# A change to a kernel

A Trainium2 kernel in raw Bass. Each change is traced through the code before it is run; then its result is given, and at the end why.

## The inputs

From the reference program:

~~~python
kernel_name = 'mk_seq_postln_d1_jaxref_r8_5fa99a'
_drawn_inputs = setup_inputs
def setup_inputs(seed: int=0):
    np.random.seed(seed)
    _w = jnp.asarray
    def _L0_attn_setup():
        import jax, jax.numpy as jnp
        import numpy as np
        from jax import lax
        D_MODEL, D_STATE, D_CONV, EXPAND = (128, 16, 4, 2)
        D_INNER = EXPAND * D_MODEL
        B, L = (2, 256)
        key = jax.random.key(seed)
        ks = jax.random.split(key, 8)
        s_in = 1.0 / np.sqrt(D_MODEL)
        s_xp = 1.0 / np.sqrt(D_INNER)
        x = jax.random.normal(ks[0], (B, L, D_MODEL), dtype=jnp.float32)
        W_in = jax.random.uniform(ks[1], (2 * D_INNER, D_MODEL), minval=-s_in, maxval=s_in)
        conv_w = jax.random.uniform(ks[2], (D_INNER, 1, D_CONV), minval=-0.5, maxval=0.5)
        conv_b = jax.random.uniform(ks[3], (D_INNER,), minval=-0.5, maxval=0.5)
        W_xproj = jax.random.uniform(ks[4], (1 + 2 * D_STATE, D_INNER), minval=-s_xp, maxval=s_xp)
        W_dt = jax.random.uniform(ks[5], (D_INNER, 1), minval=-1.0, maxval=1.0)
        b_dt = jax.random.uniform(ks[6], (D_INNER,), minval=-1.0, maxval=1.0)
        A_log = jnp.log(jnp.broadcast_to(jnp.arange(1, D_STATE + 1, dtype=jnp.float32), (D_INNER, D_STATE)))
        D = jnp.ones((D_INNER,), dtype=jnp.float32)
        W_out = jax.random.uniform(ks[7], (D_MODEL, D_INNER), minval=-s_xp, maxval=s_xp)
        return {'x': x, 'W_in': W_in, 'conv_w': conv_w, 'conv_b': conv_b, 'W_xproj': W_xproj, 'W_dt': W_dt, 'b_dt': b_dt, 'A_log': A_log, 'D': D, 'W_out': W_out}
    _L0_attn_in = _L0_attn_setup()
    def _L0_ffn_setup():
        import jax, jax.numpy as jnp
        import numpy as np
        D_MODEL = 128
        HIDDEN = 512
        N_EXPERTS = 8
        TOP_K = 2
        key = jax.random.key(seed)
        k_x, k_r, k_w1, k_w2 = jax.random.split(key, 4)
        x = jax.random.normal(k_x, (2, 128, D_MODEL), dtype=jnp.float32)
        Wr = jax.random.normal(k_r, (D_MODEL, N_EXPERTS), dtype=jnp.float32) * 0.02
        W1 = jax.random.normal(k_w1, (N_EXPERTS, D_MODEL, HIDDEN), dtype=jnp.float32) * 0.02
        W2 = jax.random.normal(k_w2, (N_EXPERTS, HIDDEN, D_MODEL), dtype=jnp.float32) * 0.02
        return {'x': x, 'Wr': Wr, 'W1': W1, 'W2': W2}
    _L0_ffn_in = _L0_ffn_setup()
    _d = {'L0_attn_x': _L0_attn_in['x'], 'L0_attn_W_in': _L0_attn_in['W_in'], 'L0_attn_conv_w': _L0_attn_in['conv_w'], 'L0_attn_conv_b': _L0_attn_in['conv_b'], 'L0_attn_W_xproj': _L0_attn_in['W_xproj'], 'L0_attn_W_dt': _L0_attn_in['W_dt'], 'L0_attn_b_dt': _L0_attn_in['b_dt'], 'L0_attn_A_log': _L0_attn_in['A_log'], 'L0_attn_D': _L0_attn_in['D'], 'L0_attn_W_out': _L0_attn_in['W_out'], 'L0_ffn_Wr': _L0_ffn_in['Wr'], 'L0_ffn_W1': _L0_ffn_in['W1'], 'L0_ffn_W2': _L0_ffn_in['W2']}
    _x0 = _d['L0_attn_x']
    _d['L0_attn_x'] = jax.random.normal(jax.random.fold_in(jax.random.key(seed), 1), (8, 512, 128), dtype=_x0.dtype)
    del _x0
    return _d
def setup_inputs(seed=0):
    import zlib
    import numpy as np
    out = dict(_drawn_inputs(seed))
    spreads = {'L0_attn_D': (1.0, 0.6)}
    factors = {'L0_attn_W_xproj': 8.0, 'L0_attn_W_dt': 8.0, 'L0_attn_b_dt': 8.0, 'L0_attn_A_log': 8.0}
    for name, (base, spread) in spreads.items():
        noise = np.random.default_rng([zlib.crc32(name.encode()), seed]).standard_normal(out[name].shape)
        drawn = base * np.exp(spread * noise) if base else spread * noise
        out[name] = jnp.asarray(drawn.astype(out[name].dtype))
    for name, factor in factors.items():
        out[name] = (out[name] * factor).astype(out[name].dtype)
    return out
~~~

## The kernel

This version passes the check below. Parts that the changes do not touch are left out, as marked.

~~~python
import concourse.bass as bass
from concourse import mybir
from contextlib import ExitStack
F32 = mybir.dt.float32
BF16 = mybir.dt.bfloat16
ALU = mybir.AluOpType
ACT = mybir.ActivationFunctionType
P = 128
B, L, DM = 8, 512, 128
DI, NS, KC = 256, 16, 4
NH = DI // P
TT = L // P
NT = B * TT
EPS = 1e-5
NE, HID = 8, 512
HC = HID // P
RING = 8
NSL = -(-(NT + NE - 1) // RING) * RING
YLAG = 5
BLEAD = 2
PE_CONV0 = 11
PE_CONV1 = 0
PE_DT = 4
PE_BC = 5
PE_OUT = 10
PE_Z0 = 7
PE_Z1 = 10
ACT_Z1 = 11
ACT_CONV0 = 15
ACT_CONV1 = 5
ACT_SILUZ = 5
ACT_DT = 8
ACT_EXP = 8
ACT_BC = 8
ACT_SQ = 9
ACT_SQ3 = 10
ACT_MID = 12
ACT_NORM = 3
ACT_Z0 = 11
DVE_GATE = 3
DVE_LOG = 7
DVE_DELTA = 11
DVE_REST = 8
DVE_LOW = 11
DVE_RES = 11
DVE_STAT = 12
DVE_SHIFT = 15
POOL_NORM = 12
POOL_U = 11
TURN = 24
LAST_CHOOSE = 6
LAST_RANK = 7
LAST_OUT = 7
LAST_RES = 8
LAST_STAT = 8
LAST_SHIFT = 10
LAST_NORM = 8
STAGE = 4
XW = DM + 2
NTOK = NT * P
GT = 4
NG = NT // GT
PARTS = ((0, (B - 2) * TT), ((B - 2) * TT, NT))
EG = PARTS[0][1] // GT
LOG_PQ = [(1.0093576036046876, 1.1060657414085027), (-0.08225355201896584, 3.257478545131043),
          (-1.42473938465796, 2.7021118179052617), (-2.321691391327299, 0.43240818485899907)]
LOG_C = 0.005232626352594947
class Batch:
    def __init__(self, pair, base):
        self.pair, self.base = pair, base
        self.n = 2 * pair + base
        self.turn = pair + base // 2
        self.par = base % 2
        self.first = isinstance(pair, int) and self.n == 0
        self.before_last = isinstance(pair, int) and self.n == B - 2
        self.has_two_before = not (isinstance(pair, int) and self.n < 2)
        self.has_two_more = not (isinstance(pair, int) and self.n > B - 3)
    def step(self, d):
        return Batch(self.pair, self.base + d)
    def unit(self, s):
        return self.n * NS + s
class Tile:
    def __init__(self, ring, base):
        self.n = RING * ring + base
        self.const = isinstance(self.n, int)
        self.k, self.turn = base % RING, ring + base // RING
        self.s = base % STAGE
        self.sturn = RING // STAGE * ring + base // STAGE
def wait(eng, sem, value):
    if isinstance(value, int) and value <= 0:
        return
    eng.wait_ge(sem, value)
def build(nc, x, xT, winN, winzT, conv_w, conv_b, wxT, w_dt, b_dt, a_log, d_skip, woutT, wr, w1, w2, out):
    ctx = ExitStack()
    with ctx:
        def sb(name, shape, dt=F32):
            return ctx.enter_context(nc.sbuf_tensor(name, shape, dt))
        def pb(name, shape, dt=F32):
            return ctx.enter_context(nc.psum_tensor(name, shape, dt))
        def sem(name):
            return ctx.enter_context(nc.semaphore(name))
# ... lines 102 to 109 left out
        A = sb("A", [P, NH, NS])
# ... lines 111 to 147 left out
        csb = sb("csb", [P, NB4, L])
        x1 = sb("x1", [P, NT, XW])
        w1_sb = hs[:, :, :, :].rearrange("p b h t -> p (b h t)")
        w2_sb = hc[:, :, :, :].rearrange("p b h t -> p (b h t)")
        hid = da[:, 0:2, :, :].rearrange("p b h t -> p (b h) t")
        hidT = da[:, 2:4, :, :].rearrange("p b h t -> p (b h) t")
        room = sq[:, :, :, :].rearrange("p a h t -> p (a h t)")
        rows_at, turned_at, res_at = 0, RING * XW, RING * XW + STAGE * P
        xs_sb = room[:, rows_at:turned_at].rearrange("p (i c) -> p i c", c=XW)
        xsT = room[:, turned_at:res_at].rearrange("p (i c) -> p i c", c=P)
        res = room[:, res_at:res_at + STAGE * DM].rearrange("p (i c) -> p i c", c=DM)
        xflat = x1[:, :, :].rearrange("p t c -> p (t c)")
        xTs = x1[:, :, :].rearrange("p (b t) c -> p b (t c)", b=B)
        XS = TT * XW
        wr_sb = sb("wr_sb", [P, NE])
        zero = sb("zero", [P, XW])
        tri = sb("tri", [P, P], BF16)
        ones = sb("ones", [P, P], BF16)
        x1T = sb("x1T", [P, 2, GT * P])
        key8 = sb("key8", [P, NT, NE])
        lgt = sb("lgt", [P, NT, NE])
        m1 = sb("m1", [P, NT])
        m2 = sb("m2", [P, NT])
        kmax = sb("kmax", [P, NT])
        key = sb("key", [P, NT, NE])
        hot = sb("hot", [P, NT, NE])
        hotb = [sb(f"hotb{i}", [P, NE, b - a], BF16) for i, (a, b) in enumerate(PARTS)]
        restl = sb("restl", [P, NT, NE])
        carry = [sb(f"carry{i}", [P, NE, b - a]) for i, (a, b) in enumerate(PARTS)]
        upto = [sb(f"upto{i}", [P, NE, b - a]) for i, (a, b) in enumerate(PARTS)]
# ... lines 178 to 180 left out
        ends = sb("ends", [P, 2, NE])
        first_rows = sb("first_rows", [P, NE])
        room_rows = sb("room_rows", [P, NE])
        after = sb("after", [P, NE])
        jump = sb("jump", [P, NE])
        over = sb("over", [P, NE, PARTS[1][1] - PARTS[1][0]])
        start = sb("start", [P, NE])
        slotf = sb("slotf", [P, NT])
        slot = sb("slot", [P, NT], mybir.dt.uint32)
        tno = sb("tno", [1, NSL, 2 * NE])
        past = sb("past", [1, NSL, 2 * NE])
        share = sb("share", [1, NSL, 2 * NE])
        expf = sb("expf", [1, NSL])
        exps = sb("exps", [1, NSL], mybir.dt.int32)
        wtop = sb("wtop", [P, NT])
        st2 = sb("st2", [P, STAGE, 6])
        mv2 = sb("mv2", [P, STAGE, 2])
        ve2 = sb("ve2", [P, STAGE])
        rs2 = sb("rs2", [P, STAGE])
        num = sb("num", [P, STAGE], mybir.dt.uint32)
        toki = sb("toki", [P, NT], mybir.dt.int32)
        ones_f = sb("ones_f", [P, NE])
        trif = sb("trif", [P, P])
        iot = sb("iot", [P, NT, NE], mybir.dt.int32)
        tnoi = sb("tnoi", [1, NSL, 2 * NE], mybir.dt.int32)
        c_d = nc.dram_tensor("C_rows", (2, NS, L), F32, kind="Internal").ap()
        xs_d = nc.dram_tensor("sorted_tokens", (NSL * P, XW), F32, kind="Internal").ap()
        BU = [pb(f"BU{i}", [P, NH, L]) for i in range(2)]
        CB = pb("CB", [P, L])
        b_bank = lambda s: BU[s % NB4 // 2][:, s % 2, :]
        Y = pb("Y", [P, NH, L])
        PJ = pb("PJ", [P, L])
        s_wc = sem("conv_weights_in")
        s_w = sem("weights_in")
        s_id = sem("ident_made")
        s_pick = sem("pick_made")
        s_shift = sem("shifts_ready")
        s_rows = sem("rows_made")
        s_diag = sem("diag_made")
# ... lines 220 to 259 left out
        s_x1 = sem("x1_ready")
        s_out = [sem(f"stored{i}") for i in range(STAGE)]
        s_we = sem("expert_weights_in")
        s_zc = sem("zero_cleared")
        s_zs = sem("zero_made")
        s_zf = sem("sorted_tokens_cleared")
        s_carry = sem("carry_ones")
        s_lgt = sem("logits_copied")
# ... lines 268 to 280 left out
        s_sc = sem("tokens_sorted")
        s_xs = [sem(f"sorted_tile_in{i}") for i in range(RING)]
        s_tx = sem("sorted_tile_transposed")
        s_txc = sem("sorted_tile_copied")
# ... lines 285 to 296 left out
        block = ctx.enter_context(nc.Block())
        def sequences(eng, body, last):
            body(Batch(0, 0))
            body(Batch(0, 1))
            with eng.Fori(1, B // 2 - 1) as pair:
                body(Batch(pair, 0))
                body(Batch(pair, 1))
            body(Batch(0, B - 2))
            last(Batch(0, B - 1))
        def sorted_tiles(eng, step):
            for i in range(RING):
                step(lambda d, i=i: Tile(0, i + d))
            with eng.Fori(1, NSL // RING - 1) as ring:
                for i in range(RING):
                    step(lambda d, i=i: Tile(ring, i + d))
            for i in range(RING):
                step(lambda d, i=i: Tile(NSL // RING - 1, i + d))
        @block.sync
        def _(sp):
            for dst, src in ((cw[:, :, :], conv_w), (win_nat[:, :, :], winN)):
                sp.dma_start(dst, src).then_inc(s_wc, 16)
            sp.dma_start(xTs[:, 0, KC - 1:KC - 1 + L], xT[:, 0, :]).then_inc(s_xT[0], 16)
            for dst, src in ((cb[:, :], conv_b), (wx[:, :, :], wxT), (wdt[:, :], w_dt), (bdt[:, :], b_dt),
                             (alog[:, :, :], a_log), (winz[:, :], winzT), (dsk[:, :], d_skip),
                             (wout[:, :, :], woutT), (wr_sb[:, :], wr)):
                sp.dma_start(dst, src).then_inc(s_w, 16)
            sp.dma_start(xTs[:, 1:, KC - 1:KC - 1 + L], xT[:, 1:, :]).then_inc(s_xT[1], 16)
            sp.wait_ge(s_zs, 1)
            sp.dma_start(xs_d.rearrange("(j p) c -> p j c", p=P),
                         zero[:, :].unsqueeze(1).to_broadcast([P, NSL, XW])).then_inc(s_zf, 16)
            def load_tokens(b):
                sp.dma_start(xtok[:, b.par, :, :], x[:, bass.ds(b.n * TT, TT), :]).then_inc(s_xt[b.par], 16)
            def c_out(b):
                sp.wait_ge(s_cr, b.n + 1)
                sp.dma_start(c_d[b.par], crow[NS:2 * NS, b.par, :]).then_inc(s_cd, 16)
            def spread_c(b, s):
                if s == 0:
                    sp.wait_ge(s_cd, 16 * (b.n + 1))
                if s % 2 == 1:
                    wait(sp, s_hc, b.unit(s) - NB4 + 2)
                sp.dma_start(csb[:, s % NB4, :],
                             c_d[b.par, s:s + 1, :].to_broadcast([P, L])).then_inc(s_C[s % NB4], 16)
            load_tokens(Batch(0, 0))
            c_out(Batch(0, 0))
            def body(b):
                for s in range(NS):
                    if s == 12 and not b.first:
                        sp.wait_ge(s_oa, b.n)
                    spread_c(b, s)
                    if s == 12:
                        load_tokens(b.step(1))
                    if s == 14:
                        c_out(b.step(1))
            def last_body(b):
                for s in range(NS):
                    spread_c(b, s)
            sequences(sp, body, last_body)
            sp.wait_ge(s_hc, B * NS)
            sp.dma_start(w1_sb.rearrange("p (e h) -> p e h", e=NE), w1).then_inc(s_we, 16)
            sp.wait_ge(s_y, B * NS * NH)
            sp.dma_start(w2_sb.rearrange("p (e k c) -> p e k c", e=NE, k=HC), w2).then_inc(s_we, 16)
            def load_tile(j):
                wait(sp, s_r2, j.n - RING + 1)
                wait(sp, s_num, j.n - RING + 1)
                sp.dma_start(xs_sb[:, j.k, :], xs_d[bass.ds(j.n * P, P), :]).then_inc(s_xs[j.k], 16)
            sp.wait_ge(s_sc, 16 * NT)
            for j in range(RING):
                load_tile(Tile(0, j))
            def step(tile):
                j = tile(RING)
                if not j.const or j.n < NSL:
                    load_tile(j)
            sorted_tiles(sp, step)
        @block.tensor
        def _(pe):
            pe.wait_ge(s_wc, 32)
            for h in range(NH):
                pe.wait_ge(s_diag, (h + 1) * KC)
                for k in range(KC):
                    last = nc.tensor.matmul((PJ, CB)[h][:, k * P:(k + 1) * P], win_nat[:, h, :], diagw[:, h, k, :],
                                            start=True, stop=True)
                last.then_inc(s_wcp, 1)
            pe.wait_ge(s_prep, 1)
            def conv(b, h, taps=range(KC), bank=PJ):
                if 0 in taps:
                    if b.first:
                        pe.wait_ge(s_wcc, h + 1)
                    if h == 0:
                        if b.first:
                            pe.wait_ge(s_xT[0], 16)
                        elif isinstance(b.n, int) and b.n == 1:
                            pe.wait_ge(s_xT[1], 16)
                        wait(pe, s_zr, 2 * b.n)
                    elif not b.first:
                        pe.wait_ge(s_cx, 2 * b.n + 1)
                for k in taps:
                    last = nc.tensor.matmul(bank[:, :], wconv[:, h, k, :], xflat[:, bass.ds(b.n * XS + k, L)],
                                            start=(k == 0), stop=(k == KC - 1))
                if KC - 1 in taps:
                    last.then_inc(s_conv, 1)
            def dt(b):
                pe.wait_ge(s_xc, b.n + 1)
                for h in range(NH):
                    last = nc.tensor.matmul(PJ[:, :], wdtb[:, h, :], xc[:, b.par, h, :],
                                            start=(h == 0), stop=(h == NH - 1))
                last.then_inc(s_dt, 1)
            def bc(b):
                pe.wait_ge(s_xc, b.n + 1)
                wait(pe, s_rest, b.n)
                wait(pe, s_cr, b.n)
                wait(pe, s_oa, b.n - 2)
                for h in range(NH):
                    last = nc.tensor.matmul(CB[0:96, :], wbc[:, h, :, :].rearrange("p a s -> p (a s)"),
                                            xc[:, b.par, h, :], start=(h == 0), stop=(h == NH - 1))
                last.then_inc(s_bc, 1)
            def z(b, h):
                if h == 0:
                    pe.wait_ge(s_dtu, 4 * (b.n + 1))
                else:
                    pe.wait_ge(s_zr, 2 * b.n + 1)
                nc.tensor.matmul(PJ[:, :], winz[:, h * P:(h + 1) * P], xflat[:, bass.ds(b.n * XS + KC - 1, L)],
                                 start=True, stop=True).then_inc(s_z, 1)
            def out_proj(b, bank, tiles=range(TT)):
                if 0 in tiles:
                    pe.wait_ge(s_yg, b.n + 1)
                for j in tiles:
                    for h in range(NH):
                        last = nc.tensor.matmul(bank[:, j * P:(j + 1) * P], yg[:, h, j * P:(j + 1) * P],
                                                wout[:, h, :], start=(h == 0), stop=(h == NH - 1))
                if TT - 1 in tiles:
                    last.then_inc(s_o, 1)
            def spread_b(b, s):
                if s == 0:
                    pe.wait_ge(s_lo, b.n + 1)
                wait(pe, s_ub, b.unit(s) - NB4 + 1)
                nc.tensor.matmul(b_bank(s), pick[:, s, :], parts[:, b.par, :],
                                 start=True, stop=True).then_inc(s_B, 1)
# ... lines 434 to 440 left out
            first = Batch(0, 0)
            conv(first, 0)
            conv(first, 1, bank=BU[0][:, 0, :])
            pe.wait_ge(s_prep, 3)
            pe.wait_ge(s_w, 144)
            dt(first)
            bc(first)
            pe.wait_ge(s_prep, 5)
            z(first, 0)
            pe.wait_ge(s_pick, 1)
            for s in range(BLEAD):
                spread_b(first, s)
            z(first, 1)
            conv(first.step(1), 0)
            def half_slot(b, s, h, more):
                if h == 0 and s + BLEAD < NS:
                    spread_b(b, s + BLEAD)
                elif h == 0 and more:
                    spread_b(b.step(1), s + BLEAD - NS)
                if s >= YLAG:
                    y_sum(b, s - YLAG, h)
                elif not b.first:
                    y_sum(b.step(-1), s - YLAG + NS, h)
            def early_routing(step):
                g, stage = divmod(step, 3)
                if 0 <= g < EG and stage == 0:
                    if g == 0:
                        pe.wait_ge(s_zr, 2 * B)
                    turn_tokens(g, PJ)
                if 0 <= g < EG and stage == 2:
                    if g == 0:
                        pe.wait_ge(s_oa, B - 2)
                    logits(g)
            def body(b):
                nb = b.step(1)
                for s in range(NS):
                    for h in range(NH):
                        half_slot(b, s, h, True)
                        if b.before_last:
                            early_routing(2 * s + h - TURN)
                        if s in (PE_CONV1, PE_CONV1 + 1):
                            conv(nb, 1, [2 * (s - PE_CONV1) + h])
                        if s in (PE_CONV0, PE_CONV0 + 1) and b.has_two_more:
                            conv(b.step(2), 0, [2 * (s - PE_CONV0) + h])
                        if s == PE_DT and h == 1:
                            dt(nb)
                        if s == PE_BC and h == 1:
                            bc(nb)
                        if s in (PE_OUT, PE_OUT + 1) and not b.first:
                            if s == PE_OUT and h == 0:
                                pe.wait_ge(s_rest, b.n + 2)
                                pe.wait_ge(s_cr, b.n + 2)
                            out_proj(b.step(-1), CB, [2 * (s - PE_OUT) + h])
                        if s == PE_Z0 and h == 1:
                            z(nb, 0)
                        if s == PE_Z1 and h == 1:
                            z(nb, 1)
            def last_body(b):
                for s in range(NS):
                    for h in range(NH):
                        half_slot(b, s, h, False)
                        if s in (LAST_OUT, LAST_OUT + 1):
                            if s == LAST_OUT and h == 0:
                                pe.wait_ge(s_lgt, 1)
                            out_proj(b.step(-1), CB, [2 * (s - LAST_OUT) + h])
                        early_routing(2 * (NS + s) + h - TURN)
                        if s == LAST_RANK and h == 1:
                            ranks(0, PJ)
                for s in range(NS - YLAG, NS):
                    for h in range(NH):
                        y_sum(b, s, h)
                pe.wait_ge(s_ub, B * NS)
                pe.wait_ge(s_oa, B - 1)
                turn_tokens(EG, BU[0][:, 0, :])
                pe.wait_ge(s_slot, 1)
                out_proj(b, PJ)
                logits(EG)
# ... lines 518 to 542 left out
            def tile_in(j):
                pe.wait_ge(s_xs[j.k], 16 * (j.turn + 1))
                wait(pe, s_txc, j.n)
                nc.tensor.transpose(CB[:, 0:P], xs_sb[:, j.k, 0:DM], ident[:, :]).then_inc(s_tx, 1)
            def expert(j):
                return pe.value_load(exps[0:1, bass.ds(j.n, 1)], min_val=0, max_val=NE - 1)
# ... lines 549 to 570 left out
            def step(tile):
                j = tile(0)
                if not j.const or j.n + 2 < NSL:
                    tile_in(tile(2))
                if not j.const or j.n + 1 < NSL:
                    up(tile(1))
                turn_hidden(j)
                if not j.const or j.n >= 1:
                    down(tile(-1))
# ... lines 580 to 587 left out
        def _(act):
# ... lines 589 to 597 left out
            def copy_conv(b, h, bank=PJ):
                act.wait_ge(s_conv, 2 * b.n + h + 1)
                nc.scalar.activation(cx[:, h, :], bank[:, :], ACT.Identity, bias=cb[:, h:h + 1]).then_inc(s_cx, 1)
            def silu_x(b):
                act.wait_ge(s_cx, 2 * b.n + 2)
                wait(act, s_y, ((b.n - 2) * NS + 1) * NH)
                nc.scalar.activation(xc[:, b.par, :, :], cx[:, :, :], ACT.Silu).then_inc(s_xc, 1)
            def silu_z(b):
                act.wait_ge(s_zr, 2 * b.n + 2)
                wait(act, s_yg, b.n - 1)
                nc.scalar.activation(sz[:, b.par, :, :], zraw[:, :, :], ACT.Silu).then_inc(s_sz, 1)
            def softplus_in(b):
                act.wait_ge(s_dt, b.n + 1)
                wait(act, s_dl, b.n)
                for h in range(NH):
                    nc.scalar.activation(ex[:, h, :], PJ[:, :], ACT.Abs, scale=wdt[:, h:h + 1],
                                         bias=bdt[:, h:h + 1]).then_inc(s_dtu, 1)
                    nc.scalar.activation(relu[:, h, :], PJ[:, :], ACT.Relu, scale=wdt[:, h:h + 1],
                                         bias=bdt[:, h:h + 1]).then_inc(s_dtu, 1)
            def softplus_exp(b):
                act.wait_ge(s_dtu, 4 * (b.n + 1))
                nc.scalar.activation(ex[:, :, :], ex[:, :, :], ACT.Exp, scale=-1.0).then_inc(s_e, 1)
            def square(b, i):
                act.wait_ge(s_e, b.n + 1)
                nc.scalar.activation(sq[:, i, :, :], ex[:, :, :], ACT.Square, bias=logp[:, i:i + 1]).then_inc(s_sq, 1)
            def bc_high(b):
                act.wait_ge(s_bc, b.n + 1)
                wait(act, s_B, (b.n - 1) * NS)
                nc.scalar.copy(parts[:, b.par, :], CB[0:96, :]).then_inc(s_hi, 1)
            def bc_mid(b):
                act.wait_ge(s_rest, b.n + 1)
                nc.scalar.copy(parts[32:64, b.par, :], rest[32:64, :]).then_inc(s_mid, 1)
                wait(act, s_lo, b.n)
                nc.scalar.copy(mid[64:96, :], rest[64:96, :]).then_inc(s_mid, 1)
            def copy_z(b, h):
                act.wait_ge(s_z, 2 * b.n + h + 1)
                wait(act, s_sz, b.n)
                nc.scalar.copy(zraw[:, h, :], PJ[:, :]).then_inc(s_zr, 1)
            def decay(b, s):
                n = b.unit(s)
                if s == 0:
                    act.wait_ge(s_dl, b.n + 1)
                wait(act, s_h, n - NB4 + 1)
                for h in range(NH):
                    nc.scalar.activation(da[:, s % NB4, h, 1:], delta[:, b.par, h, 1:], ACT.Exp,
                                         scale=A[:, h, s:s + 1]).then_inc(s_a, 1)
            def c_rows(b):
                act.wait_ge(s_bc, b.n + 1)
                for i in range(NB4):
                    wait(act, s_C[i], 16 * (NS // NB4) * (b.n - 1))
                nc.scalar.copy(crow[:, b.par, :], CB[0:2 * NS, :]).then_inc(s_cr, 1)
            def normalize(b):
                act.wait_ge(s_shift, b.n + 1)
                for j in range(TT):
                    nc.scalar.activation(x1[:, bass.ds(b.n * TT + j, 1), 0:DM].rearrange("p a c -> p (a c)"),
                                         rs[:, j, :], ACT.Identity, bias=shifts[:, j:j + 1],
                                         scale=rstd[:, j:j + 1]).then_inc(s_x1, 1)
# ... lines 655 to 660 left out
            square(first, 0)
            bc_high(first)
            c_rows(first)
            square(first, 1)
            square(first, 2)
            bc_mid(first)
            square(first, 3)
            copy_z(first, 0)
            def body(b):
                nb = b.step(1)
                for s in range(NS):
                    decay(b, s)
                    if s == ACT_CONV1:
                        copy_conv(nb, 1)
                        silu_x(nb)
                    if s == ACT_SILUZ:
                        silu_z(b)
                    if s == ACT_DT:
                        softplus_in(nb)
                    if s == ACT_EXP:
                        softplus_exp(nb)
                        square(nb, 0)
                    if s == ACT_BC:
                        bc_high(nb)
                        c_rows(nb)
                    if s == ACT_SQ:
                        square(nb, 1)
                        square(nb, 2)
                    if s == ACT_SQ3:
                        square(nb, 3)
                    if s == ACT_MID:
                        bc_mid(nb)
                    if s == ACT_NORM and b.has_two_before:
                        normalize(b.step(-2))
                    if b.first and s == 1:
                        copy_z(b, 1)
                    if b.first and s == 2:
                        copy_conv(nb, 0)
                    if s == ACT_Z0:
                        copy_z(nb, 0)
                    if s == ACT_Z1:
                        copy_z(nb, 1)
                    if b.before_last:
                        early_copies(s)
                    if s == ACT_CONV0 and b.has_two_more:
                        copy_conv(b.step(2), 0)
            def early_copies(unit):
                for g in range(EG):
                    if unit == (TURN + 3 * g) // 2 + 2:
                        copy_turned(g, PJ)
            def copy_turned(g, bank):
                act.wait_ge(s_xTp, g + 1)
                wait(act, s_lo8, g - 1)
                nc.scalar.copy(x1T[:, g % 2, :], bank[:, :]).then_inc(s_xTc, 1)
            def exp_difference(part):
                a, e = PARTS[part]
                act.wait_ge(s_dd, part + 1)
                nc.scalar.activation(wtop[:, a:e], m2[:, a:e], ACT.Exp).then_inc(s_ed, 1)
            def last_body(b):
                for s in range(NS):
                    decay(b, s)
                    if s == ACT_SILUZ:
                        silu_z(b)
                    if s == ACT_NORM:
                        normalize(b.step(-2))
                    early_copies(NS + s)
                    if s == NS - 1:
                        exp_difference(0)
                normalize(b.step(-1))
# ... lines 730 to 734 left out
            def copy_tile(j):
                act.wait_ge(s_tx, j.n + 1)
                wait(act, s_m1, j.n - STAGE + 1)
                nc.scalar.copy(xsT[:, j.s, :], CB[:, 0:P]).then_inc(s_txc, 1)
            def gelu(j):
                act.wait_ge(s_m1, j.n + 1)
                wait(act, s_th, j.n - STAGE + 1)
                nc.scalar.activation(hid[:, j.s, :], BU[0][:, j.k % 2, :], ACT.Gelu).then_inc(s_ge, 1)
            def step(tile):
                j = tile(0)
                if not j.const or j.n + 2 < NSL:
                    copy_tile(tile(2))
                if not j.const or j.n + 1 < NSL:
                    gelu(tile(1))
            copy_tile(Tile(0, 0))
            copy_tile(Tile(0, 1))
            gelu(Tile(0, 0))
            sorted_tiles(act, step)
        @block.vector
        def _(dve):
# ... lines 755 to 767 left out
            last.then_inc(s_prep, 1)
            nc.vector.tensor_copy(wdtb[:, :, :], wx[:, :, 0:1].to_broadcast([P, NH, P])).then_inc(s_prep, 1)
            for h in range(NH):
                nc.vector.tensor_scalar(diagd[:, h, :], ident[:, :], dsk[:, h:h + 1], None, ALU.mult).then_inc(s_prep, 1)
            dve.wait_ge(s_rows, 5)
            nc.vector.tensor_copy(pick[:, :, :], rows[0:96, 0:NS].unsqueeze(2).to_broadcast([96, NS, P])).then_inc(s_pick, 1)
            dve.wait_ge(s_iot, 5)
            nc.vector.memset(ones[:, :], 1.0).then_inc(s_tri, 1)
# ... lines 776 to 787 left out
            def bc_rest(b):
                dve.wait_ge(s_hi, b.n + 1)
                dve.wait_ge(s_cr, b.n + 1)
                wait(dve, s_mid, 2 * b.n)
                nc.vector.tensor_tensor(rest[:, :], CB[0:96, :], parts[:, b.par, :], ALU.subtract).then_inc(s_rest, 1)
            def bc_low(b):
                dve.wait_ge(s_mid, 2 * b.n + 2)
                nc.vector.tensor_tensor(parts[64:96, b.par, :], rest[64:96, :], mid[64:96, :],
                                        ALU.subtract).then_inc(s_lo, 1)
            def log_step(b, i):
                dve.wait_ge(s_sq, 4 * b.n + i + 1)
                if i:
                    dve.wait_ge(s_lg, 4 * b.n + i)
                before = ex[:, :, :] if i == 0 else sq[:, i - 1, :, :]
                nc.vector.scalar_tensor_tensor(sq[:, i, :, :], sq[:, i, :, :], LOG_PQ[i][1], before,
                                               ALU.add, ALU.mult).then_inc(s_lg, 1)
            def make_delta(b):
                dve.wait_ge(s_lg, 4 * b.n + 4)
                wait(dve, s_a, (b.n - 1) * NS * NH)
                nc.vector.scalar_tensor_tensor(delta[:, b.par, :, :], sq[:, 3, :, :], LOG_C, relu[:, :, :],
                                               ALU.mult, ALU.add).then_inc(s_dl, 1)
            def make_ub(b, s):
# ... lines 810 to 813 left out
                wait(dve, s_hc, n - NB4 + 1)
                nc.vector.tensor_tensor(hs[:, s % NB4, :, :], b_bank(s).unsqueeze(1).to_broadcast([P, NH, L]),
                                        u[:, b.par, :, :], ALU.mult).then_inc(s_ub, 1)
            def scan(b, s):
# ... lines 818 to 823 left out
            def unit(b, s, more):
                if s + 1 < NS:
                    make_ub(b, s + 1)
                elif more:
                    make_ub(b.step(1), 0)
                scan(b, s)
            def gate(b):
                dve.wait_ge(s_y, (b.n + 1) * NS * NH)
                dve.wait_ge(s_sz, b.n + 1)
                wait(dve, s_o, b.n)
                nc.vector.tensor_tensor(yg[:, :, :], Y[:, :, :], sz[:, b.par, :, :], ALU.mult).then_inc(s_yg, 1)
            def add_residual(b, bank=CB):
                dve.wait_ge(s_o, b.n + 1)
                dve.wait_ge(s_xt[b.par], 16 * (b.turn + 1))
                wait(dve, s_x1, TT * b.n)
                nc.vector.tensor_tensor(rs[:, :, :].rearrange("p j c -> p (j c)"), bank[:, :],
                                        xtok[:, b.par, :, :].rearrange("p j c -> p (j c)"),
                                        ALU.add).then_inc(s_oa, 1)
# ... lines 842 to 859 left out
            first = Batch(0, 0)
            log_step(first, 0)
            bc_rest(first)
            log_step(first, 1)
            log_step(first, 2)
            bc_low(first)
            log_step(first, 3)
            make_delta(first)
            dve.wait_ge(s_dl, 1)
            nc.vector.tensor_tensor(u[:, 0, :, :], delta[:, 0, :, :], xc[:, 0, :, :], ALU.mult).then_inc(s_u, 1)
            make_ub(first, 0)
            def body(b):
                nb = b.step(1)
                post = not b.first
                for s in range(NS):
                    unit(b, s, True)
                    if s == DVE_GATE and post:
                        gate(b.step(-1))
                    if DVE_LOG <= s < DVE_LOG + 4:
                        log_step(nb, s - DVE_LOG)
                    if s == DVE_REST:
                        bc_rest(nb)
                    if s == DVE_LOW:
                        bc_low(nb)
                    if s == DVE_DELTA:
                        make_delta(nb)
                    if s == DVE_RES and post:
                        add_residual(b.step(-1))
                    if s == DVE_STAT and post:
                        stats(b.step(-1))
                        mean_var(b.step(-1))
                    if s == DVE_SHIFT and post:
                        shift(b.step(-1))
            steps = [0]
            def link(ins):
                steps[0] += 1
                ins.then_inc(s_rt, 1)
                dve.wait_ge(s_rt, steps[0])
            AX = mybir.AxisListType.X
            def token_numbers():
                dve.wait_ge(s_z, 2 * B)
                nc.vector.tensor_copy(x1[:, :, DM + 1:DM + 2], toki[:, :].unsqueeze(2)).then_inc(s_tok, 1)
            def choose(part):
                a, e = PARTS[part]
                n = e - a
                def per_tile(v):
                    return v.unsqueeze(2).to_broadcast([P, n, NE])
                lg, k, ht = lgt[:, a:e, :], key[:, a:e, :], hot[:, a:e, :]
                dve.wait_ge(s_lo8, e // GT)
# ... lines 909 to 920 left out
            def weigh(part):
                a, e = PARTS[part]
                dve.wait_ge(s_ed, part + 1)
                link(nc.vector.tensor_scalar(wtop[:, a:e], wtop[:, a:e], 1.0, None, ALU.add))
                nc.vector.reciprocal(x1[:, a:e, DM:DM + 1], wtop[:, a:e].unsqueeze(2)).then_inc(s_wt, 1)
            def count(part, bank):
                n = NE * (PARTS[part][1] - PARTS[part][0])
# ... lines 928 to 943 left out
            def full_tiles():
                link(nc.vector.tensor_single_scalar(cnti[:, :], cnti[:, :], 7, ALU.logical_shift_right))
            def place_early():
# ... lines 947 to 955 left out
                link(nc.vector.tensor_tensor(pos[0][:, :, :], pos[0][:, :, :],
                                             first_rows[:, :].unsqueeze(2).to_broadcast([P, NE, n]), ALU.add))
                to_slots(0)
            def place_late():
                n = PARTS[1][1] - PARTS[1][0]
                last_early = upto[0][:, :, PARTS[0][1] - PARTS[0][0] - 1]
                def per_expert(v):
                    return v.unsqueeze(2).to_broadcast([P, NE, n])
# ... lines 964 to 986 left out
            def last_body(b):
                for s in range(NS):
                    unit(b, s, False)
                    if s == 1:
                        token_numbers()
                    if s == LAST_CHOOSE:
                        choose(0)
                    if s == NS - 1:
                        weigh(0)
                    if s == DVE_GATE:
                        gate(b.step(-1))
                    if s == LAST_RES:
                        add_residual(b.step(-1))
                    if s == LAST_STAT:
                        stats(b.step(-1))
                        mean_var(b.step(-1))
                    if s == LAST_SHIFT:
                        shift(b.step(-1))
                place_early()
                gate(b)
                add_residual(b, PJ)
                stats(b)
                mean_var(b)
                shift(b)
# ... lines 1011 to 1015 left out
            def copy_hidden(j):
                dve.wait_ge(s_th, j.n + 1)
                wait(dve, s_m2, j.n - STAGE + 1)
                nc.vector.tensor_copy(hidT[:, j.s, :], BU[1][:, j.k % 2, :]).then_inc(s_thc, 1)
            def add_expert(j):
                dve.wait_ge(s_m2, j.n + 1)
                wait(dve, s_out[j.s], 16 * j.sturn)
                nc.vector.scalar_tensor_tensor(res[:, j.s, :], Y[:, j.k % 2, 0:DM], xs_sb[:, j.k, DM:DM + 1],
                                               xs_sb[:, j.k, 0:DM], ALU.mult, ALU.add).then_inc(s_r2, 1)
# ... lines 1025 to 1030 left out
            def variance2(j):
                dve.wait_ge(s_mv2, j.n + 1)
                wait(dve, s_pw, j.n - STAGE + 1)
                nc.vector.tensor_scalar(ve2[:, j.s:j.s + 1], mv2[:, j.s, 1:2], EPS, None, ALU.add).then_inc(s_ve2, 1)
            def final_norm(j):
# ... lines 1036 to 1038 left out
            def step(tile):
                j = tile(0)
                if not j.const or j.n + 1 < NSL:
                    copy_hidden(tile(1))
                add_expert(j)
                if not j.const or j.n >= 2:
                    final_norm(tile(-2))
                stats2(j)
                variance2(j)
            copy_hidden(Tile(0, 0))
            sorted_tiles(dve, step)
            final_norm(Tile(0, NSL - 2))
            final_norm(Tile(0, NSL - 1))
        @block.gpsimd
        def _(pool):
            nc.gpsimd.memset(ident[:, :], 0.0).then_inc(s_id, 1)
            pool.wait_ge(s_id, 1)
            nc.gpsimd.affine_select(out=ident[:, :], in_=ident[:, :], compare_op=ALU.not_equal, fill=1.0, base=0,
                                    pattern=[[-1, P]], channel_multiplier=1).then_inc(s_id, 1)
            nc.gpsimd.memset(half_neg[:, :], -0.5).then_inc(s_rows, 1)
            nc.gpsimd.memset(rows[:, :], 0.0).then_inc(s_rows, 1)
            for i in range(3):
                pool.wait_ge(s_rows, i + 2)
                nc.gpsimd.affine_select(out=rows[:, :], in_=rows[:, :], compare_op=ALU.not_equal, fill=1.0,
                                        base=-2 * NS * i, pattern=[[-1, 2 * NS]],
                                        channel_multiplier=1).then_inc(s_rows, 1)
            nc.gpsimd.memset(zero[:, :], 0.0).then_inc(s_zc, 1)
            pool.wait_ge(s_zc, 1)
            nc.gpsimd.memset(zero[:, DM + 1:DM + 2], float(NTOK)).then_inc(s_zs, 1)
            nc.gpsimd.iota(iot[:, :, :], pattern=[[0, NT], [-1, NE]], base=NE, channel_multiplier=0).then_inc(s_iot, 1)
            nc.gpsimd.memset(trif[:, :], 1.0).then_inc(s_iot, 1)
            pool.wait_ge(s_iot, 2)
            nc.gpsimd.affine_select(out=trif[:, :], in_=trif[:, :], compare_op=ALU.is_gt, fill=0.0, base=0,
                                    pattern=[[1, P]], channel_multiplier=-1).then_inc(s_iot, 1)
            pool.wait_ge(s_iot, 3)
            nc.gpsimd.iota(tnoi[:, :, :], pattern=[[1, NSL], [0, 2 * NE]], base=0, channel_multiplier=0).then_inc(s_iot, 1)
            nc.gpsimd.iota(toki[:, :], pattern=[[P, NT]], base=0, channel_multiplier=1).then_inc(s_iot, 1)
            pool.wait_ge(s_iot, 5)
            def times_c(b, s):
                n = b.unit(s)
                pool.wait_ge(s_h, n + 1)
                pool.wait_ge(s_C[s % NB4], 16 * (NS // NB4 * b.n + s // NB4 + 1))
                wait(pool, s_y, NH * (n - NB4 + 1))
                nc.gpsimd.tensor_tensor(hc[:, s % NB4, :, :], hs[:, s % NB4, :, :],
                                        csb[:, s % NB4, :].unsqueeze(1).to_broadcast([P, NH, L]),
                                        ALU.mult).then_inc(s_hc, 1)
            def make_u(b):
                pool.wait_ge(s_dl, b.n + 1)
                wait(pool, s_ub, NS * (b.n - 1))
                nc.gpsimd.tensor_tensor(u[:, b.par, :, :], delta[:, b.par, :, :], xc[:, b.par, :, :],
                                        ALU.mult).then_inc(s_u, 1)
            def norm(b):
                wait(pool, s_x1, TT * b.n)
                pool.wait_ge(s_ve, 2 * b.n + 2)
                nc.gpsimd.tensor_tensor(rstd[:, :], vare[:, :], half_neg[:, :], ALU.pow).then_inc(s_rstd, 1)
            def body(b):
                post = not b.first
                for s in range(NS):
                    times_c(b, s)
                    if s == POOL_U:
                        make_u(b.step(1))
                    if s == POOL_NORM and post:
                        norm(b.step(-1))
            def last_body(b):
                for s in range(NS):
                    times_c(b, s)
                    if s == LAST_NORM:
                        norm(b.step(-1))
                pool.wait_ge(s_tok, 1)
                pool.wait_ge(s_zf, 16)
                pool.wait_ge(s_slot, 1)
                pool.wait_ge(s_wt, 1)
                pool.wait_ge(s_x1, PARTS[0][1])
                for t in range(*PARTS[0]):
                    if t == POOL_LAST_NORM:
                        norm(b)
                    rows_out(t)
                pool.wait_ge(s_slot, 2)
                pool.wait_ge(s_wt, 2)
                pool.wait_ge(s_x1, NT)
                for t in range(*PARTS[1]):
                    rows_out(t)
            def rows_out(t):
                nc.gpsimd.indirect_dma_start(xs_d, bass.IndirectOffsetOnAxis(ap=slot[:, t:t + 1], axis=0),
                                             x1[:, t, :], None).then_inc(s_sc, 16)
            POOL_LAST_NORM = 8
            sequences(pool, body, last_body)
            def scatter(n):
                pool.wait_ge(s_fin, n + 1)
                pool.wait_ge(s_num, n + 1)
                nc.gpsimd.indirect_dma_start(out, bass.IndirectOffsetOnAxis(ap=num[:, n % STAGE:n % STAGE + 1], axis=0),
                                             res[:, n % STAGE, :], None, bounds_check=NTOK - 1,
                                             oob_is_err=False).then_inc(s_out[n % STAGE], 16)
            for n in range(NSL):
                if n >= 2:
                    scatter(n - 2)
                pool.wait_ge(s_ve2, n + 1)
                wait(pool, s_fin, n - STAGE + 1)
                nc.gpsimd.tensor_tensor(rs2[:, n % STAGE:n % STAGE + 1], ve2[:, n % STAGE:n % STAGE + 1],
                                        half_neg[:, 0:1], ALU.pow).then_inc(s_pw, 1)
            scatter(NSL - 2)
            scatter(NSL - 1)
            for k in range(STAGE):
                pool.wait_ge(s_out[k], 16 * NSL // STAGE)
def kernel(**inputs):
    import numpy as np
    import concourse.bacc as bacc
    from concourse.bass_utils import run_bass_kernel_spmd
    nc = bacc.Bacc("TRN2", target_bir_lowering=False, num_devices=1)
    w = {k[3:]: np.asarray(v) for k, v in inputs.items()}
    halves = lambda a: np.ascontiguousarray(a.reshape(NH, P, -1).transpose(1, 0, 2))
    x = w["attn_x"].reshape(B * TT, P, DM)
    arrays = {
        "x": np.ascontiguousarray(x.transpose(1, 0, 2)),
        "xT": np.ascontiguousarray(w["attn_x"].transpose(2, 0, 1)),
        "winN": halves(w["attn_W_in"][:DI]),
# ... lines 1155 to 1167 left out
    args = [nc.dram_tensor(f"in_{k}", v.shape, mybir.dt.from_np(v.dtype), kind="ExternalInput").ap()
            for k, v in arrays.items()]
    out = nc.dram_tensor("out_dram", (NTOK, DM), F32, kind="ExternalOutput").ap()
# ... lines 1171 to 1174 left out
~~~

## The check

Each version is built for the chip and then run in the instruction-level simulator with its race detector on. The run must end, and the outputs must be finite and agree with the reference within bounds. A version can fail by a data race, a semaphore race, a deadlock, NaN or inf, wrong values, a read of memory that it has not written, or a refusal by the build. The simulator fills memory that was never written with NaN and refuses most reads of bytes that still belong to an earlier tile.

## Change 1, to the kernel above

~~~diff
--- before.py
+++ after.py
@@ -15,7 +15,8 @@
 NE, HID = 8, 512
 HC = HID // P
 RING = 8
-NSL = -(-(NT + NE - 1) // RING) * RING
+NSL = NT + NE - 1
+RINGS = -(-NSL // RING)
 YLAG = 5
 BLEAD = 2
 PE_CONV0 = 11
@@ -47,6 +48,7 @@
 DVE_SHIFT = 15
 POOL_NORM = 12
 POOL_U = 11
+LATE = 1
 TURN = 24
 LAST_CHOOSE = 6
 LAST_RANK = 7
@@ -72,6 +74,7 @@
         self.turn = pair + base // 2
         self.par = base % 2
         self.first = isinstance(pair, int) and self.n == 0
+        self.late = LATE if self.first else 0
         self.before_last = isinstance(pair, int) and self.n == B - 2
         self.has_two_before = not (isinstance(pair, int) and self.n < 2)
         self.has_two_more = not (isinstance(pair, int) and self.n > B - 3)
@@ -204,7 +207,7 @@
         iot = sb("iot", [P, NT, NE], mybir.dt.int32)
         tnoi = sb("tnoi", [1, NSL, 2 * NE], mybir.dt.int32)
         c_d = nc.dram_tensor("C_rows", (2, NS, L), F32, kind="Internal").ap()
-        xs_d = nc.dram_tensor("sorted_tokens", (NSL * P, XW), F32, kind="Internal").ap()
+        xs_d = nc.dram_tensor("sorted_tokens", (RINGS * RING * P, XW), F32, kind="Internal").ap()
         BU = [pb(f"BU{i}", [P, NH, L]) for i in range(2)]
         CB = pb("CB", [P, L])
         b_bank = lambda s: BU[s % NB4 // 2][:, s % 2, :]
@@ -306,11 +309,11 @@
         def sorted_tiles(eng, step):
             for i in range(RING):
                 step(lambda d, i=i: Tile(0, i + d))
-            with eng.Fori(1, NSL // RING - 1) as ring:
+            with eng.Fori(1, RINGS - 1) as ring:
                 for i in range(RING):
                     step(lambda d, i=i: Tile(ring, i + d))
-            for i in range(RING):
-                step(lambda d, i=i: Tile(NSL // RING - 1, i + d))
+            for i in range(NSL - RING * (RINGS - 1)):
+                step(lambda d, i=i: Tile(RINGS - 1, i + d))
         @block.sync
         def _(sp):
             for dst, src in ((cw[:, :, :], conv_w), (win_nat[:, :, :], winN)):
@@ -323,7 +326,7 @@
             sp.dma_start(xTs[:, 1:, KC - 1:KC - 1 + L], xT[:, 1:, :]).then_inc(s_xT[1], 16)
             sp.wait_ge(s_zs, 1)
             sp.dma_start(xs_d.rearrange("(j p) c -> p j c", p=P),
-                         zero[:, :].unsqueeze(1).to_broadcast([P, NSL, XW])).then_inc(s_zf, 16)
+                         zero[:, :].unsqueeze(1).to_broadcast([P, RINGS * RING, XW])).then_inc(s_zf, 16)
             def load_tokens(b):
                 sp.dma_start(xtok[:, b.par, :, :], x[:, bass.ds(b.n * TT, TT), :]).then_inc(s_xt[b.par], 16)
             def c_out(b):
@@ -367,6 +370,8 @@
                 if not j.const or j.n < NSL:
                     load_tile(j)
             sorted_tiles(sp, step)
+            for j in range(NSL, RINGS * RING):
+                sp.wait_ge(s_xs[j % RING], 16 * RINGS)
         @block.tensor
         def _(pe):
             pe.wait_ge(s_wc, 32)
@@ -450,8 +455,6 @@
             pe.wait_ge(s_pick, 1)
             for s in range(BLEAD):
                 spread_b(first, s)
-            z(first, 1)
-            conv(first.step(1), 0)
             def half_slot(b, s, h, more):
                 if h == 0 and s + BLEAD < NS:
                     spread_b(b, s + BLEAD)
@@ -478,22 +481,27 @@
                         half_slot(b, s, h, True)
                         if b.before_last:
                             early_routing(2 * s + h - TURN)
-                        if s in (PE_CONV1, PE_CONV1 + 1):
-                            conv(nb, 1, [2 * (s - PE_CONV1) + h])
-                        if s in (PE_CONV0, PE_CONV0 + 1) and b.has_two_more:
-                            conv(b.step(2), 0, [2 * (s - PE_CONV0) + h])
-                        if s == PE_DT and h == 1:
+                        k = s - b.late
+                        if b.first and s == 0 and h == 1:
+                            z(b, 1)
+                        if b.first and s == 1:
+                            conv(nb, 0, [2 * h, 2 * h + 1])
+                        if k - b.late in (PE_CONV1, PE_CONV1 + 1):
+                            conv(nb, 1, [2 * (k - b.late - PE_CONV1) + h])
+                        if k in (PE_CONV0, PE_CONV0 + 1) and b.has_two_more:
+                            conv(b.step(2), 0, [2 * (k - PE_CONV0) + h])
+                        if k == PE_DT and h == 1:
                             dt(nb)
-                        if s == PE_BC and h == 1:
+                        if k == PE_BC and h == 1:
                             bc(nb)
                         if s in (PE_OUT, PE_OUT + 1) and not b.first:
                             if s == PE_OUT and h == 0:
                                 pe.wait_ge(s_rest, b.n + 2)
                                 pe.wait_ge(s_cr, b.n + 2)
                             out_proj(b.step(-1), CB, [2 * (s - PE_OUT) + h])
-                        if s == PE_Z0 and h == 1:
+                        if k == PE_Z0 and h == 1:
                             z(nb, 0)
-                        if s == PE_Z1 and h == 1:
+                        if k == PE_Z1 and h == 1:
                             z(nb, 1)
             def last_body(b):
                 for s in range(NS):
@@ -670,39 +678,40 @@
                 nb = b.step(1)
                 for s in range(NS):
                     decay(b, s)
-                    if s == ACT_CONV1:
+                    k = s - b.late
+                    if k == ACT_CONV1:
                         copy_conv(nb, 1)
                         silu_x(nb)
-                    if s == ACT_SILUZ:
+                    if k == ACT_SILUZ:
                         silu_z(b)
-                    if s == ACT_DT:
+                    if k == ACT_DT:
                         softplus_in(nb)
-                    if s == ACT_EXP:
+                    if k == ACT_EXP:
                         softplus_exp(nb)
                         square(nb, 0)
-                    if s == ACT_BC:
+                    if k == ACT_BC:
                         bc_high(nb)
                         c_rows(nb)
-                    if s == ACT_SQ:
+                    if k == ACT_SQ:
                         square(nb, 1)
                         square(nb, 2)
-                    if s == ACT_SQ3:
+                    if k == ACT_SQ3:
                         square(nb, 3)
-                    if s == ACT_MID:
+                    if k == ACT_MID:
                         bc_mid(nb)
                     if s == ACT_NORM and b.has_two_before:
                         normalize(b.step(-2))
-                    if b.first and s == 1:
+                    if b.first and s == 2:
                         copy_z(b, 1)
-                    if b.first and s == 2:
+                    if b.first and s == 4:
                         copy_conv(nb, 0)
-                    if s == ACT_Z0:
+                    if k == ACT_Z0:
                         copy_z(nb, 0)
-                    if s == ACT_Z1:
+                    if k == ACT_Z1:
                         copy_z(nb, 1)
                     if b.before_last:
                         early_copies(s)
-                    if s == ACT_CONV0 and b.has_two_more:
+                    if s == min(ACT_CONV0 + b.late, NS - 1) and b.has_two_more:
                         copy_conv(b.step(2), 0)
             def early_copies(unit):
                 for g in range(EG):
@@ -873,15 +882,16 @@
                 post = not b.first
                 for s in range(NS):
                     unit(b, s, True)
+                    k = s - b.late
                     if s == DVE_GATE and post:
                         gate(b.step(-1))
-                    if DVE_LOG <= s < DVE_LOG + 4:
-                        log_step(nb, s - DVE_LOG)
-                    if s == DVE_REST:
+                    if DVE_LOG <= k < DVE_LOG + 4:
+                        log_step(nb, k - DVE_LOG)
+                    if k == DVE_REST:
                         bc_rest(nb)
-                    if s == DVE_LOW:
+                    if k == DVE_LOW:
                         bc_low(nb)
-                    if s == DVE_DELTA:
+                    if k == DVE_DELTA:
                         make_delta(nb)
                     if s == DVE_RES and post:
                         add_residual(b.step(-1))
@@ -1095,7 +1105,7 @@
                 post = not b.first
                 for s in range(NS):
                     times_c(b, s)
-                    if s == POOL_U:
+                    if s - b.late == POOL_U:
                         make_u(b.step(1))
                     if s == POOL_NORM and post:
                         norm(b.step(-1))
@@ -1139,7 +1149,7 @@
             scatter(NSL - 2)
             scatter(NSL - 1)
             for k in range(STAGE):
-                pool.wait_ge(s_out[k], 16 * NSL // STAGE)
+                pool.wait_ge(s_out[k], 16 * len(range(k, NSL, STAGE)))
 def kernel(**inputs):
     import numpy as np
     import concourse.bacc as bacc
~~~

### Trace

1. The hunks, in order.
- Constants: `NSL` goes from 40 to 39 (NT=32, NE=8) and `RINGS` = 5 is added. `LATE = 1` is new, and `b.late` is 1 only for the constant batch 0.
- `xs_d` and its clearing DMA use `RINGS * RING` = 40 tiles, as before. `tno`, `past`, `share`, `expf`, `exps` and `tnoi` shrink to 39.
- `sorted_tiles`: Fori(1, 4), then a tail of 39-32 = 7 steps.
- SP: a final wait on `s_xs[7]`.
- PE: `z(first, 1)` and `conv(batch 1, 0)` move from the prelude into body 0. The other next-batch work there shifts by one slot, and `conv(nb, 1)` by two. Touched: PJ, CB, s_z, s_zr, s_cx, s_conv.
- ACT: next-batch work of body 0 shifts by one. `copy_z(b, 1)` moves to s=2, `copy_conv(nb, 0)` to s=4.
- DVE: the log, rest, low and delta steps shift by one in body 0. Pool: `make_u` shifts by one.
- Pool's end: the counts waited for on `s_out[k]`.

2. Tile indices. Ring 0 gives 0..7, Fori rings 1..3 give 8..31, and the tail gives `Tile(4, 0..6)` = 32..38. With `tile(2)` under `j.n + 2 < NSL`, j=36 handles 38 and j=37 skips. `tile(1)` reaches 38 at j=37. `final_norm(tile(-2))` covers 0..36, then `NSL - 2` and `NSL - 1` add 37 and 38. PE's closing lines are left out; `down(tile(-1))` reaches 37 inside the steps, and nothing printed shows how 38 is closed.

3. Does SP load a tile beyond the last one? In the Fori, `j = tile(RING)` is not constant, so ring 3, i=7 loads n=39. The source rows are 4992..5119 of 5120, which exist and were cleared (`s_zf`). The destination is `xs_sb[:, 7, :]`, held by tile 31. `wait(sp, s_r2, j.n - RING + 1)` and the same wait on s_num require 32, so add_expert(31) and the num read are finished. The PE transpose of tile 31 comes before that add_expert through s_tx, s_txc, s_m1 and s_m2. No write races with a reader.

4. Is the unused load ever waited for? Slot 7 loads 7, 15, 23, 31 and 39, five times 16 = 80. The new wait is `range(39, 40)`, `s_xs[7] >= 16 * RINGS` = 80. The skill's page on DMA warns of two DMAs in flight sharing one semaphore. Load 39 is issued only after s_r2 reaches 32, hence after load 31 landed and PE passed its wait at 64, so only one is in flight there.

5. Output stores: slots 0, 1 and 2 get 10 scatters each (slot 2: 2..38), slot 3 gets 9 (3..35). `16 * len(range(k, NSL, STAGE))` gives 160, 160, 160, 144, which are reachable and exact. The Pool loop runs n=0..38 with scatters 0..36, then 37 and 38. `add_expert` waits `16 * j.sturn`; for 38 that is slot 2, 9*16 = 144, all earlier uses.

6. Are 39 tiles enough for the rows? With 4096 rows over 8 experts, the sum of ceil(c/128) is at most floor((4096 + 8*127)/128) = 39. The placement code (count, place_early, place_late) is partly left out. The original formula before rounding was also NT + NE - 1. That code has no hunk; whether it keeps to one partial tile per expert cannot be read from the print.

7. Body 0 start on PE. The prelude ends with z(0,0) in PJ and spread_b 0 and 1. At s=0 h=1, `z(b, 1)` waits s_zr >= 1, met by the ACT prelude's `copy_z(first, 0)`, so PJ has been read. At s=1 h=0, after spread_b(3), `conv(nb, 0, [0, 1])` waits s_xT[1] and s_zr >= 2. ACT gives that at s=2, where copy_z(0,1) waits s_z >= 2. decay(0..3) need no s_h, since NB4 is 4 by `b_bank`. At h=1, taps 2 and 3 follow and s_conv becomes 3.

8. Can conv(nb, 1) lock? It runs at s=2,3 (`k - b.late` = 0,1) with taps 0..3 and waits s_cx >= 3, raised by ACT's `copy_conv(nb, 0)` at s=4, after decay(4). decay(4) needs s_h >= 1, scan(0), which follows make_ub(1). PE has already issued spread_b 0..4 by then, so DVE can reach unit 3. Some printed lines of make_ub and scan are missing, but the visible waits ask for nothing beyond issued work. No cycle; PJ holding conv(nb,0) is read before it is overwritten.

9. Next on ACT, s=6: copy_conv(nb,1) waits s_conv >= 4, from PE s=3. PE s=3 needs s_ub >= 2 for spread_b(5), given in DVE unit 0. silu_x(nb) follows and s_xc becomes 2. PE `dt(nb)` at s=5 h=1 waits for it. ACT reaches it through decay(6), s_h >= 3, needing spread_b up to 3. PE has also issued y_sum(0) at s=5, so Pool's times_c(4), s_y >= 2, is free. This closes too. The s_xc wait also protects PJ for dt.

10. bc(nb), PE s=6: s_rest >= 1 and s_cr >= 1 were met in the prelude, so CB is free. ACT s=9 runs softplus_in (s_dt >= 2), exp, square 0, bc_high and c_rows (s_bc >= 2). z(nb,0) at PE s=8 h=1 waits s_dtu >= 8 from ACT s=9. decay(9) needs s_h >= 6, scan(5), and spread_b up to 10 is issued.

11. DVE in body 0: log_step 0 at s=8 waits s_sq >= 5 from ACT s=9, which needs only s_h >= 6; DVE has finished scan(8) by then. bc_rest and log 1 at s=9 need ACT s=9 and s=10 (s_h >= 7). Log 2 at s=10 needs square 2 from ACT s=10, log 3 at s=11 needs ACT s=11 (s_h >= 8). bc_low at s=12 needs s_mid >= 4 from ACT s=13 (s_h >= 10). make_delta follows. Every wait points to ACT work whose scan lies behind DVE.

12. ACT s=12: copy_z(nb,0) has s_z >= 3 from PE s=8. copy_z(nb,1) needs s_z >= 4, PE s=11 h=1, which waits s_zr >= 3 from the copy just before it. s_sz >= 1 was met at s=6 by silu_z(b). conv(batch 2, 0) on PE at s=12,13 waits s_zr >= 4, the ACT s=12 copy. Its copy_conv is at `min(16, 15)` = 15, so it does not fall off the loop, and s_conv >= 5 is met. Batch 1's conv(2,1) waits s_cx >= 5.

13. Pool make_u(nb) at s=12 waits s_dl >= 2. DVE at s=12 needs make_ub(13), s_hc >= 10, already issued by Pool; no cycle. make_ub(nb,0) at DVE s=15 comes later. spread_b(nb, 0) at PE s=14 waits s_lo >= 2, from DVE s=12. SP's c_out at s=14 needs s_cr >= 2, from ACT s=9.

14. Could a Fori batch inherit the shift? `first` needs an integer pair with n=0, so batches 1..7 have late 0, and `k - b.late` equals s. Their schedule is as before. x1 is overwritten by normalize(0) only in batch 2, after z(0,1) and conv(1,·) were consumed through s_zr and s_xc.

15. Weighing: no fault follows from the printed lines. The riskiest new access is conv(nb, 0)/conv(nb, 1) in PJ with copies moved to ACT s=2 and s=4, closed by `wait(pe, s_zr, 2 * b.n)` and `pe.wait_ge(s_cx, 2 * b.n + 1)`. Next is load 39, closed by the s_r2 wait at 32 and the final wait at 80. The remaining doubt is in the omitted placement and tail lines. The forecast is a pass.

Verdict before the run: it passes the check (chance of passing: 90 in 100).

### Result

The version passed the check.

## Why change 1 passed

A near version failed with a semaphore race:

~~~text
SemaphoreRace: The program ends on core 0 but no engine of the core is ordered after these semaphore increments. Wait for each on core 0 before the program ends (a plain Pool drain also waits for Pool's own DMAs):
  semaphore $184 sorted_tile_in7: SP (I-448) (incremented it to 80)
~~~

From that version to this one:

~~~diff
--- before.py
+++ after.py
@@ -371,4 +371,6 @@
                     load_tile(j)
             sorted_tiles(sp, step)
+            for j in range(NSL, RINGS * RING):
+                sp.wait_ge(s_xs[j % RING], 16 * RINGS)
         @block.tensor
         def _(pe):
~~~

SP's load loop is the weak place. In the `Fori`, `j = tile(RING)` is never constant, so `if not j.const or j.n < NSL` lets tile 39 through at ring 3, i=7. With NSL now 39, no step uses tile 39: the tail stops at 38, and `if not j.const or j.n + 2 < NSL` keeps PE from `tile_in` of 39. Before the change NSL was 40, and PE's `pe.wait_ge(s_xs[j.k], 16 * (j.turn + 1))` for tile 39 waited for 80 on slot 7. That wait disappeared with the tile.

The new `sp.wait_ge(s_xs[j % RING], 16 * RINGS)` runs once, for j=39, on `s_xs[7]` at 80. Slot 7 receives loads 7, 15, 23, 31 and 39, which is 5 × 16 = 80, so the wait is exact and reachable.

The near version lacks only these two lines. Its message names `sorted_tile_in7`, SP and 80, with no engine ordered after the increment at the program's end. The rule comes from the message: some engine of the core must be ordered after a DMA's semaphore increment, such as this load's, before the program ends (a plain Pool drain also waits for Pool's own DMAs).

The load's destination is safe because `wait(sp, s_r2, j.n - RING + 1)` and `wait(sp, s_num, j.n - RING + 1)` both require 32, so the reads of tile 31 in that slot are finished. The shifted schedule of body 0 keeps its own waits.

On a chip. No chip run of this version is shown, and a pass in the simulator leaves that open.

The trace in hindsight. Steps 3 and 4 decided it: they found the unconditional load 39 and matched its last increment to the wait at 80. Step 4 did not say that the end of the program itself demands that wait; the near version's message shows it. Step 15 ranks this load second, behind the PJ accesses.

Steps 2 and 6 rested on left-out tail and placement lines. Steps 8 to 13 rested partly on unprinted lines of `make_ub` and `scan`. The pass settles, for the checked inputs in the simulator, that tile 38 is finished, that the rows fit in 39 tiles, and that the shifted schedule does not lock.

To carry over. When a change shortens the consumers of a ring but a dynamic loop still issues the old prefetches, list each load that no consumer waits for and check that some engine waits for its full semaphore count before the program ends.
